# A change to a kernel

A Trainium2 kernel in raw Bass for eight cores. Each change is traced through the code before it is run; then its result is given, and at the end why.

## The inputs

From the reference program:

~~~python
kernel_name = 'mk_recurrent_d2_jaxref_1024_1cded3'
~~~

The reference program's inputs, by name, type and shape, before any split over the cores:

~~~text
L0_attn_x: float32 [8, 2048, 1024]
L0_attn_Wq: float32 [16, 64, 1024]
L0_attn_bq: float32 [16, 64]
L0_attn_Wk: float32 [16, 64, 1024]
L0_attn_bk: float32 [16, 64]
L0_attn_Wv: float32 [16, 64, 1024]
L0_attn_bv: float32 [16, 64]
L0_ffn_w_gate: float32 [2816, 1024]
L0_ffn_w_up: float32 [2816, 1024]
L0_ffn_w_down: float32 [1024, 2816]
L1_attn_norm_w: float32 [1024]
L1_attn_A_w: float32 [1024, 1024]
L1_attn_A_b: float32 [1024]
L1_attn_B_w: float32 [1024, 1024]
L1_attn_C_w: float32 [1024, 1024]
L1_attn_D_w: float32 [1024, 1024]
L1_attn_out_w: float32 [1024, 1024]
L1_attn_out_b: float32 [1024]
L1_ffn_norm_weight: float32 [1024]
L1_ffn_gate_w: float32 [8, 1024]
L1_ffn_w1: float32 [8, 2048, 1024]
L1_ffn_b1: float32 [8, 2048]
L1_ffn_w2: float32 [8, 1024, 2048]
L1_ffn_b2: float32 [8, 1024]
~~~

## The kernel

This version passes the check below. Parts that the changes do not touch are left out, as marked.

~~~python
import numpy as np
import ml_dtypes
import concourse.bass as bass
import concourse.mybir as mybir
from concourse.bass_types import AP
from concourse.bass_utils import run_bass_kernel_spmd
F32 = mybir.dt.float32
BF16 = mybir.dt.bfloat16
I32 = mybir.dt.int32
I16 = mybir.dt.int16
AF = mybir.ActivationFunctionType
ALU = mybir.AluOpType
AX = mybir.AxisListType
B, S, D = 8, 2048, 1024
NT = S // 128
# ... lines 16 to 22 left out
KB = 1024
# ... lines 24 to 42 left out
        self.which = which
# ... lines 44 to 80 left out
class _NSWrap:
# ... lines 82 to 84 left out
    def alloc_sbuf_tensor(self, name, shape, dtype, **kw):
        return self._nc.alloc_sbuf_tensor(self._pfx + name, shape, dtype, **kw)
# ... lines 87 to 96 left out
def strided_ap(t, offset, dims):
    b = t[:]
    return AP(b.tensor, b.offset + offset, [list(b.ap[0])] + [list(d) for d in dims])
def done_by(inst, ctr, n=1):
    inst.then_inc(ctr.h, n)
    return (ctr, ctr.bump(n))
def after(eng, *tokens):
    for t in tokens:
        if t is not None:
            eng.wait_ge(t[0].h, t[1])
def make_consts(nc):
    cur = [(nc.sbuf_base + 31) // 32 * 32]
    cs = {}
    def const(name, shape, dtype):
        size = 4 if dtype in (F32, I32) else 2
        for n in shape[1:]:
            size *= n
        cs[name] = nc.alloc_sbuf_tensor_at("k_" + name, shape, dtype, offset=cur[0])
        cur[0] += (size + 31) // 32 * 32
    W8 = NT * NE
    const("ident", [128, 128], BF16)
    const("identf", [128, 128], F32)
    const("negm", [128, 128], BF16)
# ... lines 120 to 125 stand in the diff
    const("bs1", [128, 12], F32)
    const("rsum", [128, 8], F32)
    const("tri", [128, 128], BF16)
    const("ones", [128, 128], BF16)
    const("b1s", [128, 128], F32)
    const("abs", [128, ND], F32)
    const("nwa", [128, ND], F32)
    const("nw2a", [128, ND], F32)
    const("gwf", [128, ND * NE], F32)
    const("gws", [128, ND * NE], BF16)
    const("rcs", [128, 2 * NE], F32)
    const("zcol", [128, 1], F32)
    const("mv", [128, 2 * NT], F32)
    for n in ("rstd", "c0", "a1", "c1", "a2", "c2", "rq", "m1", "m2", "mx", "wt1", "wt2"):
        const(n, [128, NT], F32)
    const("nn", [128, 4], F32)
    const("sq", [128, 4], F32)
    const("rr", [128, 4], F32)
    const("lg", [128, W8], F32)
    const("ps1", [128, NT], I32)
    const("ps2", [128, NT], I32)
    const("cnt", [128, 1], F32)
    const("flag", [128, 1], I32)
    return cs, cur[0]
# ... lines 150 to 156 left out
def make_l1(nc, dram, pq, cs, big, pfx="e_"):
    x_h = dram["x1"]
# ... lines 159 to 163 left out
    w2_h = dram["w2T"]
    b2_h = dram["b2_row"]
    ident, tri, ones, b1s, abs_ = (cs[n] for n in ("ident", "tri", "ones", "b1s", "abs"))
    nwa, nw2a, gwf, gws, rcs, zcol = (cs[n] for n in ("nwa", "nw2a", "gwf", "gws", "rcs",
# ... lines 168 to 174 stand in the diff
    def place(name, shape, dtype, off):
        return nc.alloc_sbuf_tensor_at(pfx + name, shape, dtype, offset=off)
    zTa = big
# ... lines 178 to 196 left out
    def gate_set(tag, goff, woff):
        gs = {}
# ... lines 199 to 203 left out
        return gs
# ... lines 205 to 216 left out
    def b3(t, n, w):
        b = t[:]
        return AP(b.tensor, b.offset, [list(b.ap[0]), [1, n], [0, w]])
    def r3(t):
        return t[:].rearrange("p (t e) -> p t e", e=NE)
    def rc3(k):
        b = rcs[:]
        return AP(b.tensor, b.offset + k * NE, [list(b.ap[0]), [0, NT], [1, NE]])
# ... lines 225 to 231 stand in the diff
                     (nw2a, "nw2_act"), (gwf, "gw_act"), (rcs, "rt_const")):
            k_con = done_by(Y.dma_start(out=t[:], in_=dram[h].ap()), p.sac, 16)
        k_tri = done_by(G.dma_start(out=tri[:], in_=dram["tri"].ap()), p.tris, 16)
# ... lines 235 to 237 left out
        k_gw = done_by(V.tensor_tensor(
            gws[:].rearrange("p (j e) -> p j e", e=NE),
            gwf[:].rearrange("p (j e) -> p j e", e=NE), b3(nw2a, ND, NE),
# ... lines 241 to 247 left out
        def norm(t, x_, k_x1, k_x1f):
            col = slice(t, t + 1)
            mean, var = mv[:, 2 * t:2 * t + 1], mv[:, 2 * t + 1:2 * t + 2]
            after(V, k_x1[t])
            V.bn_stats(bst[:, 0:6], x_[:, 0:512])
            V.bn_stats(bst[:, 6:12], x_[:, 512:1024])
# ... lines 254 to 284 stand in the diff
            after(A, k_t.get(t - 1))
            k_x1f[t] = done_by(A.activation(xr[:], x_[:], AF.Identity, bias=c2[:, col],
                                            scale=a2[:, col]), p.sed)
            after(G, k_x1f[t], k_tst.get(t - 1), k_nw2 if t == 0 else None)
            k_t[t] = done_by(G.tensor_tensor(tb[:], xr[:], nw2b[:], ALU.mult), p.pod)
            after(Y, k_t[t])
            k_tst[t] = done_by(Y.dma_start(out=dram["trow"].ap()[t * 128:(t + 1) * 128, :],
                                           in_=tb[:]), p.tst, 16)
            yield
# ... lines 294 to 296 left out
            for j in range(ND):
                inst = T.transpose(bk[:, j * 128:(j + 1) * 128],
                                   zb[:, j * 128:(j + 1) * 128], ident[:])
            k_ztr[t] = done_by(inst, p.ted)
            after(V, k_ztr[t], k_zst.get(t - 2), k_lgt.get(t - 2))
            fb_free[b] = k = done_by(V.tensor_copy(zTt[t % 2][:], bk), p.ved)
            after(Y, k)
            k_zst[t] = done_by(Y.dma_start(out=dram["z_img"].ap()[:, t * D:(t + 1) * D],
                                           in_=zTt[t % 2][:]), (p.zls, p.zst)[t % 2], 16)
            yield
# ... lines 307 to 318 left out
        l1 = L1()
        l1.norm = norm
        l1.rest = lambda k_gu, k_dn, k_xst, k_fill: rest(
            p, k_gu, k_dn, k_xst, k_fill, k_con, k_tri, k_id, k_t, k_tst, k_zst, k_lg)
        return l1
    def rest(p, k_gu, k_dn, k_xst, k_fill, k_con, k_tri, k_id, k_t, k_tst, k_zst, k_lg):
        V, A, T, G, Y = p.ve, p.se, p.te, p.gp, p.sy
# ... lines 326 to 348 left out
        def load_piece():
# ... lines 350 to 357 left out
            if i < 4:
                d_ = ring[i][:].rearrange("p (j h) -> p j h", j=ND)
                s_ = w1_h.ap()[e].rearrange("(j p) h -> p j h", p=128) \
                    [:, :, i * 512:(i + 1) * 512]
            else:
                q = i - 4
                d_ = ring[i][:].rearrange("p (j d) -> p j d", j=4)
                s_ = w2_h.ap()[e].rearrange("(j p) d -> p j d", p=128) \
                    [:, 4 * q:4 * q + 4, :]
            piece_tok[k] = done_by(G.dma_start(out=d_, in_=s_), sem, 16)
# ... lines 368 to 371 left out
        def prep_abcd(nk, gs, extra=None):
# ... lines 373 to 406 left out
        k_m = done_by(V.tensor_tensor(msk[:], oh1[:], oh2[:], ALU.add), p.ved)
# ... lines 408 to 455 left out
        k_g = {n: {} for n in "abcd"}
# ... lines 457 to 459 left out
        def abcd(nk, gs, meanwhile=None):
            wb = gs["wb"][nk % 2]
            for ch in range(4):
                r = n_ch[0] % 2
                n_ch[0] += 1
                for n, w in (("d", 3), ("b", 1), ("a", 0), ("c", 2)):
# ... lines 466 to 484 left out
                    else:
                        after(A, k_mm, k_hT.get(r))
                        if n == "a":
                            inst = A.activation(g_[:], bank[:], AF.Sigmoid,
                                                bias=abs_[:, nk:nk + 1])
# ... lines 490 to 518 left out
        k_row = {}
# ... lines 520 to 649 left out
        def gate_tile(tc, ks):
# ... lines 651 to 653 left out
            k = done_by(A.activation(g_, g_, AF.Identity, bias=c0[:, tc:tc + 1],
                                     scale=rstd[:, tc:tc + 1]), p.sed)
# ... lines 656 to 691 left out
        k_st = {}
# ... lines 693 to 701 left out
        for tc in range(NT):
# ... lines 703 to 705 left out
            k_n = done_by(A.activation(ot[r][:], xt2[r][:], AF.Identity,
                                       bias=c0[:, tc:tc + 1], scale=rstd[:, tc:tc + 1]),
                          p.sed)
            for half in range(2):
# ... lines 710 to 720 left out
                k_ps[b] = done_by(V.tensor_tensor(o_, pq[b][:], o_, ALU.add), p.ved)
            V.drain()
            after(V, k_gy[tc])
            k_m = done_by(V.tensor_tensor(ot[r][:], ot[r][:], gy[:, tc * D:(tc + 1) * D],
                                          ALU.mult), p.ved)
            after(G, k_m, k_x2[tc])
            k_x2f[tc] = done_by(G.tensor_tensor(ot[r][:], ot[r][:], xt2[r][:], ALU.add),
                                p.pod)
            after(Y, k_x2f[tc])
            k_st[tc] = done_by(Y.dma_start(out=o_h.ap()[tc * 128:(tc + 1) * 128, :],
                                           in_=ot[r][:]), p.fin[r], 16)
        after(Y, *(k_st[NT - 4 + i] for i in range(4)))
        return flag
    return start
MAGIC = 4194304.0
def make_l0(nc, dram, pq, psum, cs, big, new_l1, pfx="a_"):
    x_h = dram["x"]
    s0_h = dram["s0"]
    x1_h = dram["x1"]
    wg_h = dram["wg_img"]
    wd_h = dram["wd_img"]
# ... lines 742 to 747 stand in the diff
    xn_at = w_at + 48 * KB
    k_at = xn_at + 16 * KB
    q_at = k_at + 32 * KB
    v_at = q_at + 16 * KB
    zone = v_at + NP * NT * 130 * 2
    wT = place("wT", [128, ND * 3 * D], BF16, w_at)
    xnT = [place(f"xnT{i}", [128, ND * 512], BF16, xn_at + i * 8 * KB) for i in range(2)]
    kT = place("kT", [128, NP * S], BF16, k_at)
    qT = [place(f"qT{i}", [128, NP * 512], BF16, q_at + i * 8 * KB) for i in range(2)]
# ... lines 757 to 759 left out
    so = [place(f"so{i}", [128, 256], F32, zone + 10 * KB + i * KB) for i in range(2)]
    xt = place("xt", [128, D], F32, zone + 12 * KB)
    xnb = [place(f"xnb{i}", [128, D], BF16, zone + (16 + 2 * i) * KB) for i in range(2)]
# ... lines 763 to 771 stand in the diff
    cq = [place(f"cq{i}", [128, HW], BF16, qz + 3 * HW * 4 + i * HW * 2) for i in range(3)]
    sz = qz + 18 * HW
    sc = [place(f"sc{i}", [128, 2 * (HW // 16)], F32, sz + i * 704) for i in range(3)]
# ... lines 775 to 779 left out
    nw2b = place("nw2b", [128, D], F32, w_at + 140 * KB)
    sb = place("sb", [128, D], F32, zone)
    gb = place("gb", [128, D], F32, zone + 4 * KB)
    xr = place("xr", [128, D], F32, zone + 8 * KB)
    zTt = [place(f"zTt{i}", [128, D], BF16, zone + (12 + 2 * i) * KB) for i in range(2)]
    zb = place("zb", [128, D], BF16, zone + 16 * KB)
    tb = place("tb", [128, D], BF16, zone + 18 * KB)
    hqT = place("hqT", [128, FFN_I], BF16, zone + 20 * KB)
    def b3(ap, w):
        return AP(ap.tensor, ap.offset, [list(ap.ap[0]), list(ap.ap[1]), [0, w]])
    def narrative(p):
        V, A, T, G, Y = p.ve, p.se, p.te, p.gp, p.sy
        for t, h in ((ident, "ident"), (negm, "negm")):
            k_id = done_by(G.dma_start(out=t[:], in_=dram[h].ap()), p.gpd, 16)
        k_w = {}
        for i, (n, col) in enumerate((("q0", 0), ("k0", D), ("v0", 2 * D), ("q1", 512),
                                      ("k1", D + 512), ("v1", 2 * D + 512))):
            k_w[n] = done_by(G.dma_start(
                out=wT[:].rearrange("p (j c) -> p j c", j=ND)[:, :, col:col + 512],
                in_=dram["wqkvT"].ap().rearrange("(j p) c -> p j c", p=128)
                [:, :, col:col + 512]), p.wqs[i], 16)
            if n == "v0":
                k_bv = done_by(G.dma_start(
                    out=bvb[:], in_=dram["bv_row"].ap().partition_broadcast(128)),
                    p.bvs, 16)
        k_ld = {}
        for i in range(4):
            k_ld[i] = done_by(Y.dma_start(out=xf[i][:], in_=x_h.ap()[i * 128:(i + 1) * 128, :]),
                              p.lxs[i], 16)
# ... lines 809 to 815 stand in the diff
            s6 = bst[:, (i % 4) * 12:(i % 4) * 12 + 12]
# ... lines 817 to 838 stand in the diff
            b = 6 + fb[0] % 2
            fb[0] += 1
            after(T, fb_free.get(b))
# ... lines 842 to 847 left out
        qk_last = {}
        k_tr = {}
        k_xf = {}
        chunk_done = {}
        done = set()
        def norm_tile(i, buf):
            after(A, k_ld[i], k_st[i], k_tr.get(i - 2))
            k_xf[i] = done_by(A.activation(xnb[i % 2][:], buf[:], AF.Identity,
                                           bias=nm0[:, i:i + 1], scale=rs0[:, i:i + 1]),
                              p.sed)
        def turn_tile(i):
            c = i // 4
            b = bank()
            bk = pq[b].bitcast(BF16)
            after(T, k_xf[i], k_id if i == 0 else None)
            for j in range(ND):
                inst = T.transpose(bk[:, j * 128:(j + 1) * 128],
                                   xnb[i % 2][:, j * 128:(j + 1) * 128], ident[:])
            k_tr[i] = done_by(inst, p.ted)
            after(V, k_tr[i], chunk_done.get(c - 2))
            fb_free[b] = k_xnT[c] = done_by(V.tensor_copy(
                strided_ap(xnT[c % 2], (i % 4) * 128, [[512, ND], [1, 128]]),
                bk.rearrange("p (j c) -> p j c", j=ND)), p.ved)
        def load_xt(i):
            after(Y, k_xf[i - 1])
            k_ld[i] = done_by(Y.dma_start(out=xt[:], in_=x_h.ap()[i * 128:(i + 1) * 128, :]),
                              p.lxs[4], 16)
        def norm_chunk(c):
# ... lines 876 to 881 stand in the diff
                turn_tile(i)
                yield
        def qk_group(which, c, hp):
# ... lines 885 to 887 left out
            for j in range(ND):
# ... lines 889 to 892 left out
                if j % 2 == 1 and j < ND - 1:
                    yield
            k = done_by(inst, p.ted)
            if hp == NP - 1:
# ... lines 897 to 903 stand in the diff
            else:
                fb_free[b] = k_k[c, hp] = done_by(A.activation(
                    dst[:, hp * S + c * 512: hp * S + (c + 1) * 512], pq[b], AF.Identity,
                    bias=bks[:, hp:hp + 1], scale=1.0), p.sed)
            yield
        def v_group(c, vh, t4):
# ... lines 910 to 912 left out
            for j in range(ND):
# ... lines 914 to 916 left out
                if j % 2 == 1 and j < ND - 1:
                    yield
# ... lines 919 to 923 left out
            bv = strided_ap(bvb, vh * 512, [[128, 4], [64, 2], [1, 64]])
            dst = strided_ap(vsb, vh * 4 * NT * 130 + tc * 130,
# ... lines 926 to 928 left out
        def chunk_tasks(c):
            for half in range(2):
# ... lines 931 to 933 left out
                for t4 in range(4):
                    yield ("v", c, half, t4), v_group(c, half, t4)
        urgent = []
        tasks = []
        cur = [None, None]
        def step():
            if cur[1] is None:
                if urgent:
                    cur[0], cur[1] = urgent.pop(0)
                elif tasks:
                    cur[0], cur[1] = tasks.pop(0)
                else:
                    return False
            if next(cur[1], "end") == "end":
                done.add(cur[0])
# ... lines 949 to 951 left out
        def need(tags):
            while not all(t in done for t in tags):
                if not step():
                    assert all(t in done for t in tags), tags
        k_row = {}
# ... lines 957 to 963 stand in the diff
            after(V, src_done, k_qfree.get(sl))
            V.tensor_reduce(s_.rearrange("p (b o) -> p b o", o=1), r3,
                            axis=AX.X, op=ALU.max, apply_absolute_value=True)
            V.drain()
            yield
            V.tensor_scalar(s_, s_, 1.0 / 6.0, 1e-12, ALU.mult, ALU.max)
            V.drain()
# ... lines 971 to 997 stand in the diff
                c_.rearrange("p (b w) -> p b w", w=16), r3, b3(s_, 16), ALU.mult), p.pod)
            return k
        units = []
        for i in range(NI):
            for w in range(2):
                units.append((dram["wgu"].ap()[w * FFN_I + i * 128: w * FFN_I + (i + 1) * 128, :],
                              D, wg_h.ap()[:, (2 * i + w) * D:(2 * i + w + 1) * D]))
        for d in range(8):
            for c0, cw in ((0, 1024), (1024, 1024), (2048, 768)):
                units.append((dram["wd"].ap()[d * 128:(d + 1) * 128, c0:c0 + cw], cw,
                              wd_h.ap()[:, d * FFN_I + c0: d * FFN_I + c0 + cw]))
        k_img = {}
        def load_unit(u):
            if u < len(units):
                src, w, _ = units[u]
                after(Y, k_qfree.get(u % 3))
                k_row[u] = done_by(Y.dma_start(out=qb[u % 3][:, 0:w], in_=src),
                                   p.wls[u % 3], 16)
        k_wtr = {}
        def turn_unit(u, k):
            _, w, dst = units[u]
            b = bank()
            bk = pq[b].bitcast(BF16)
            after(T, k)
            for j in range(w // 128):
                inst = T.transpose(bk[:, j * 128:(j + 1) * 128],
                                   cq[u % 3][:, j * 128:(j + 1) * 128], ident[:])
                if j == 3:
                    yield
            k_cfree[u % 3] = done_by(inst, p.ted)
            o_ = wst[u % 2][:, 0:w]
            if u % 2:
                after(A, k_cfree[u % 3], k_img.get(u - 2))
                fb_free[b] = k = done_by(A.activation(o_, bk[:, 0:w], AF.Identity, scale=1.0),
                                         p.sed)
            else:
                after(V, k_cfree[u % 3], k_img.get(u - 2))
                fb_free[b] = k = done_by(V.tensor_copy(o_, bk[:, 0:w]), p.ved)
            after(Y, k)
            k_img[u] = done_by(Y.dma_start(out=dst, in_=o_), p.wss[u % 2], 16)
            yield
# ... lines 1039 to 1087 stand in the diff
            tasks.append((tag, t))
            need([tag])
            quant_steps(n)
        tasks.extend(first[12:])
        for c in range(1, 4):
            tasks.append((("n", c), norm_chunk(c)))
            tasks.extend(chunk_tasks(c))
        k_zero = done_by(G.memset(xqT[0][:], 0.0), p.pod)
# ... lines 1096 to 1145 left out
        def av(u):
            qt, hp, kc = loops[u]
# ... lines 1148 to 1167 left out
        def load_slice(s, k_room):
            i0, n = slices[s]
# ... lines 1170 to 1179 left out
        for u, (qt, hp, kc) in enumerate(loops):
# ... lines 1181 to 1202 left out
            k_qk[u] = qk_last[qt] = done_by(inst, p.ted)
            if kc == nkc - 1:
                qk_hp[qt, hp] = k_qk[u]
            after(A, k_qk[u], k_av.get(u - 3))
            pb = pq[b]
            k_exp[u] = done_by(A.activation(
                strided_ap(es[u % 3], off, [[512, 2], [1, 512 - off]]),
                AP(pb.tensor, pb.offset + off, [list(pb.ap[0]), [512, 2], [1, 512 - off]]),
                AF.Exp), p.sed)
            left = last_of_qt[qt] - u + 1
            open_ = sum(1 for t in tasks if t[0][1] <= qt + 1) * 4
            credit += open_ / left if qt < 3 else 0.0
# ... lines 1215 to 1218 left out
            if urgent:
                step()
            spent += 512 - off
# ... lines 1222 to 1228 stand in the diff
                if img_next[0] == 4 and hp >= 3 and ("w", 2 * sum(slices[4]) - 1) in done:
                    load_slice(4, qk_hp[3, 2])
                    img_next[0] = 5
                if img_next[0] == 5 and hp >= 6 and ("w", 2 * sum(slices[5]) - 1) in done:
# ... lines 1233 to 1236 left out
        while step():
            pass
        for s in range(img_next[0], 6):
            load_slice(s, qk_last[3])
        k_attn = k_av[len(loops) - 1]
        n_u = len(units)
        after(Y, k_attn, qk_last[3], k_img[n_u - 1], k_img[n_u - 2])
        k_wd = done_by(Y.dma_start(out=wd[:], in_=wd_h.ap()), p.wdl, 16)
        k_s0 = [k_so[n_so[0] - 1], k_so[n_so[0] - 2]]
        k_nw2 = done_by(Y.dma_start(out=nw2b[:],
# ... lines 1247 to 1253 stand in the diff
        k_h = {}
        k_hq = {}
        k_hT = {}
# ... lines 1257 to 1266 left out
        def drive(g):
            try:
                next(g)
# ... lines 1270 to 1285 stand in the diff
        def x_turn(t):
            b = bank()
            bk = pq[b].bitcast(BF16)
            after(T, k_xq[t])
            for j in range(ND):
                inst = T.transpose(bk[:, j * 128:(j + 1) * 128],
                                   cq[2][:, j * 128:(j + 1) * 128], ident[:])
            k_cfree[2] = done_by(inst, p.ted)
            after(A, k_cfree[2], k_gu.get(t - 2), k_fill if t == 0 else None)
            fb_free[b] = k_xqT[t] = done_by(A.activation(xqT[t % 2][:], bk, AF.Identity,
                                                         scale=1.0), p.sed)
        def gate_up(t, s):
            i0, n = slices[s]
            w = n * 128
            b = 2 * (s % 2)
            hf = s // 3
            after(T, k_xqT[t], k_wg[s] if t == 0 else None)
            for half in range(2):
                after(T, k_h.get((half, s % 2)))
                for j in range(ND):
                    inst = T.matmul(pq[b + half][:, 0:w], xqT[t % 2][:, j * 128:(j + 1) * 128],
                                    strided_ap(wg, (2 * i0 + half) * D + j * 128,
                                               [[2 * D, n], [1, 128]]),
                                    start=(j == 0), stop=(j == ND - 1))
                k = done_by(inst, p.ted)
                if half == 0:
                    after(A, k, k_qfree.get(hf) if s % 3 == 0 else None)
                    o0 = (i0 - 11 * hf) * 128
                    d_ = qb[hf][:, o0:o0 + w]
                    k_h[0, s % 2] = k_s = done_by(A.activation(d_, pq[b][:, 0:w], AF.Silu),
                                                  p.sed)
            k_gu[t] = k
            after(V, k, k_s)
            k_h[1, s % 2] = k_g[hf] = done_by(V.tensor_tensor(d_, pq[b + 1][:, 0:w], d_,
                                                              ALU.mult), p.ved)
        def h_turn(t, part):
            b = bank()
            bk = pq[b].bitcast(BF16)
            c0, n = ((0, 8), (8, 3), (11, 8), (19, 3))[part]
            hf = part // 2
            if t == 0 and part == 0:
                after(A, *k_zone)
            after(T, k_hq[t, hf])
            for c in range(n):
                o0 = (c0 + c - 11 * hf) * 128
                inst = T.transpose(bk[:, c * 128:(c + 1) * 128], cq[hf][:, o0:o0 + 128],
                                   ident[:])
            k_cfree[hf] = k = done_by(inst, p.ted)
            after(A, k, k_dn.get(t - 1))
# ... lines 1335 to 1341 stand in the diff
            k_sl[t] = done_by(Y.dma_start(out=sb[:], in_=s0_h.ap()[t * 128:(t + 1) * 128, :]),
                              p.sls, 16)
            after(Y, k_x1f.get(t - 2), k_xst.get(t - 2))
# ... lines 1345 to 1350 stand in the diff
                    inst = T.matmul(pq[4 + half], hqT[:, c * 128:(c + 1) * 128],
                                    strided_ap(wd, half * 4 * FFN_I + c * 128,
                                               [[FFN_I, 4], [1, 128]]),
                                    start=(c == 0), stop=(c == NI - 1))
            k_dn[t] = done_by(inst, p.ted)
            after(A, k_dn[t], k_sg.get(t - 1))
            k_gs[t] = done_by(A.activation(gb[:], psum[:, 2048:3072], AF.Silu), p.sed)
            after(V, k_gs[t], k_sl[t])
            k_sbf[t] = k = done_by(V.tensor_tensor(gb[:], gb[:], sb[:], ALU.mult), p.ved)
            after(G, k, k_x1l[t])
            k_sg[t] = k_x1[t] = done_by(G.tensor_tensor(x1t[t % 2][:], x1t[t % 2][:], gb[:],
                                                        ALU.add), p.pod)
            after(Y, k_x1[t])
# ... lines 1364 to 1406 stand in the diff
                pass
        return l1, k_gu[NT - 1], k_dn[NT - 1], k_xst, k_fill
    return narrative
def _emit_layernorm(p, xn_out, xtile, stt, eps=1e-5, out2=None):
# ... lines 1411 to 1413 left out
    p.ve.bn_aggr(stt[:, 12:14], stt[:, 0:12])
    p.ve.drain()
    p.ve.tensor_scalar(stt[:, 14:15], stt[:, 13:14], eps, None, ALU.add) \
# ... lines 1417 to 1419 left out
    p.se.activation(stt[:, 15:16], stt[:, 14:15], AF.Sqrt).then_inc(p.sed.h, 1)
    se_sq = p.sed.bump()
    p.ve.wait_ge(p.sed.h, se_sq)
    p.ve.reciprocal(stt[:, 15:16], stt[:, 15:16])
# ... lines 1424 to 1429 left out
    inst = p.se.activation(xn_out, xtile, AF.Identity,
                           bias=stt[:, 12:13], scale=stt[:, 15:16])
    if out2 is not None:
        inst = p.se.activation(out2, xtile, AF.Identity,
                               bias=stt[:, 12:13], scale=stt[:, 15:16])
    return inst
def make_l1_attn(nc, dram, pq, pfx="c_"):
    x_h = dram["x1"]
# ... lines 1438 to 1446 left out
    xt = [nc.alloc_sbuf_tensor(f"xt{i}", [128, D], F32) for i in range(2)]
# ... lines 1448 to 1469 left out
    def narrative(p):
# ... lines 1471 to 1489 left out
        for (dst, row) in ((nwb, nwr), (obb, obr)):
            for vh in range(2):
# ... lines 1492 to 1499 left out
                p.se.activation(dst[:, vh * 512:(vh + 1) * 512], bank[:],
                                AF.Identity, scale=1.0).then_inc(p.sed.h, 1)
# ... lines 1502 to 1510 left out
        for i in range(NT):
# ... lines 1512 to 1522 left out
            _emit_layernorm(p, xn1t[sl][:], xt[sl][:], stt).then_inc(p.sed.h, 1)
# ... lines 1524 to 1533 left out
            p.ve.tensor_scalar(stt[:, 1:2], stt[:, 0:1], 1.0 / D, 1e-5,
                               ALU.mult, ALU.add).then_inc(p.ved.h, 1)
            ve_ss = p.ved.bump()
            p.se.wait_ge(p.ved.h, ve_ss)
            p.se.activation(stt[:, 2:3], stt[:, 1:2], AF.Sqrt).then_inc(p.sed.h, 1)
# ... lines 1539 to 1550 left out
            p.se.activation(xn2b[sl][:], tmp[:], AF.Identity,
                            scale=stt[:, 2:3]).then_inc(p.sed.h, 1)
# ... lines 1553 to 1578 left out
        for nk in range(ND):
# ... lines 1580 to 1592 left out
            for w in range(4):
                for ch in range(4):
# ... lines 1595 to 1612 left out
                    elif w == 1:
                        p.se.activation(gb_[:, ch * 512:(ch + 1) * 512], bank[:],
                                        AF.Identity, scale=1.0).then_inc(p.sed.h, 1)
# ... lines 1616 to 1687 left out
def make_l1_ffn(nc, dram, pq, pfx="d_"):
    x_h = dram["x1"]
# ... lines 1690 to 1701 left out
    xt = [nc.alloc_sbuf_tensor(f"xt{i}", [128, D], F32) for i in range(2)]
    tmp = nc.alloc_sbuf_tensor("tmp", [128, D], F32)
    tb = [nc.alloc_sbuf_tensor(f"tb{i}", [128, D], BF16) for i in range(2)]
# ... lines 1705 to 1726 left out
    def narrative(p):
# ... lines 1728 to 1746 left out
        for vh in range(2):
# ... lines 1748 to 1753 left out
            p.se.activation(nwb[:, vh * 512:(vh + 1) * 512], bank[:],
                            AF.Identity, scale=1.0).then_inc(p.sed.h, 1)
# ... lines 1756 to 1761 left out
        for i in range(NT):
# ... lines 1763 to 1778 left out
            p.ve.tensor_scalar(stt[:, 1:2], stt[:, 0:1], 1.0 / D, 1e-6,
                               ALU.mult, ALU.add).then_inc(p.ved.h, 1)
            ve_ss = p.ved.bump()
            p.se.wait_ge(p.ved.h, ve_ss)
            p.se.activation(stt[:, 2:3], stt[:, 1:2], AF.Sqrt).then_inc(p.sed.h, 1)
# ... lines 1784 to 1795 left out
            p.se.activation(tb[sl][:], tmp[:], AF.Identity,
                            scale=stt[:, 2:3]).then_inc(p.sed.h, 1)
# ... lines 1798 to 1817 left out
        for tc in range(NT):
# ... lines 1819 to 1830 left out
            p.se.activation(gl[:, tc * NE:(tc + 1) * NE], bank[:, 0:NE],
                            AF.Identity, scale=1.0).then_inc(p.sed.h, 1)
# ... lines 1833 to 1872 left out
        for e in range(NE):
# ... lines 1874 to 1880 left out
            for q in range(4):
                sq = qsem[q % 2]
                if e >= 1:
                    p.gp.wait_ge(p.ted.h, te_hc3_prev[q * 4 + 3])
                if q >= 2:
                    p.gp.wait_ge(sq.h, sq.v)
                p.gp.dma_start(
# ... lines 1888 to 1890 left out
                    [:, :, q * 512:(q + 1) * 512]).then_inc(sq.h, 16)
# ... lines 1892 to 1901 left out
            for vh in range(2):
# ... lines 1903 to 1907 left out
                p.se.activation(b2b[:, vh * 512:(vh + 1) * 512], bank[:],
                                AF.Identity, scale=1.0).then_inc(p.sed.h, 1)
                se_b2prev = p.sed.bump()
            for hf in range(4):
# ... lines 1912 to 1914 left out
                for hc in range(NHC2):
                    if hf == 0 and hc % 4 == 0:
                        sq, qv = w1qv[hc // 4]
                        p.te.wait_ge(sq.h, qv)
# ... lines 1919 to 1942 left out
                for tr in range(4):
                    tc = hf * 4 + tr
                    for dh in range(2):
# ... lines 1946 to 1969 left out
                        p.ve.scalar_tensor_tensor(
                            a_sl, b2b[:, dh * 512:(dh + 1) * 512], ce, a_sl,
                            ALU.mult, ALU.add).then_inc(p.ved.h, 1)
# ... lines 1973 to 2039 left out
def build_fused():
# ... lines 2041 to 2057 left out
    cs, big = make_consts(nc)
    start_l1 = make_l1(nc, dram, pq, cs, big)
    layer0 = make_l0(nc, dram, pq, psum, cs, big, start_l1)
    def narrative(p):
        l1, k_gu, k_dn, k_xst, k_fill = layer0(p)
# ... lines 2063 to 2144 left out
~~~

## The check

Each version is built for the chip and then run in the instruction-level simulator with its race detector on. The run must end, and the outputs must be finite and agree with the reference within bounds. A version can fail by a data race, a semaphore race, a deadlock, NaN or inf, wrong values, a read of memory that it has not written, or a refusal by the build. The simulator fills memory that was never written with NaN and refuses most reads of bytes that still belong to an earlier tile.

## Change 1, to the kernel above

~~~diff
--- before.py
+++ after.py
@@ -120,6 +120,9 @@
     const("bqs", [128, ND], F32)
     const("bks", [128, ND], F32)
     const("mv0", [128, 2 * NT], F32)
+    const("ckb", [128, 1], F32)
+    const("ve0", [128, NT], F32)
+    const("pw", [128, 4], F32)
     const("rs0", [128, NT], F32)
     const("nm0", [128, NT], F32)
     const("bst", [128, 4 * 12], F32)
@@ -168,7 +171,7 @@
                                                       "zcol"))
     mv, bst, rstd, c0, a1, c1, a2, c2, rq = (cs[n] for n in (
         "mv", "bs1", "rstd", "c0", "a1", "c1", "a2", "c2", "rq"))
-    nn, sq, rr, lg = (cs[n] for n in ("nn", "sq", "rr", "lg"))
+    nn, sq, rr, lg, pw = (cs[n] for n in ("nn", "sq", "rr", "lg", "pw"))
     m1, m2, mx, wt1, wt2, ps1, ps2, cnt, flag = (cs[n] for n in (
         "m1", "m2", "mx", "wt1", "wt2", "ps1", "ps2", "cnt", "flag"))
     W8 = NT * NE
@@ -225,7 +228,7 @@
     def two_banks(b):
         x = pq[b]
         return AP(x.tensor, x.offset, [list(x.ap[0]), [512, 2], [1, HALF]])
-    def start(p, bank, fb_free, bufs, k_nw2, k_id):
+    def start(p, bank, fb_free, bufs, k_nw2, k_id, k_pw):
         V, A, T, G, Y = p.ve, p.se, p.te, p.gp, p.sy
         zb, zTt, tb, xr, nw2b = (bufs[n] for n in ("zb", "zTt", "tb", "xr", "nw2b"))
         for t, h in ((b1s, "b1_act"), (abs_, "ab_act"), (nwa, "nw_act"),
@@ -254,31 +257,27 @@
             V.drain()
             V.bn_aggr(mv[:, 2 * t:2 * t + 2], bst[:])
             V.drain()
-            k = done_by(V.tensor_scalar(nn[:, 0:1], var, 1e-5, None, ALU.add), p.ved)
-            after(A, k)
-            k = done_by(A.activation(sq[:, 0:1], nn[:, 0:1], AF.Sqrt), p.sed)
+            V.tensor_scalar(rr[:, 0:1], var, 1e-5, None, ALU.add)
+            V.drain()
+            V.reciprocal(sq[:, 0:1], rr[:, 0:1])
+            V.drain()
+            V.tensor_tensor(sq[:, 1:2], var, sq[:, 0:1], ALU.mult)
+            V.drain()
+            V.tensor_scalar(rr[:, 1:2], sq[:, 1:2], 1e-5, None, ALU.add)
+            V.tensor_scalar(rr[:, 2:3], sq[:, 1:2], 1e-6, None, ALU.add)
+            k = done_by(V.tensor_scalar(rr[:, 3:4], sq[:, 1:2], 1e-5, None, ALU.add), p.ved)
+            after(G, k, k_pw)
+            k = done_by(G.tensor_tensor(nn[:], rr[:], pw[:], ALU.pow), p.pod)
             yield
             after(V, k)
-            V.reciprocal(rstd[:, col], sq[:, 0:1])
+            V.tensor_copy(rstd[:, col], nn[:, 0:1])
+            V.scalar_tensor_tensor(c0[:, col], mean, -1.0, nn[:, 0:1], ALU.mult, ALU.mult)
+            V.tensor_tensor(rq[:, col], nn[:, 2:3], nn[:, 3:4], ALU.mult)
+            V.tensor_tensor(a1[:, col], nn[:, 0:1], nn[:, 1:2], ALU.mult)
+            V.tensor_tensor(a2[:, col], nn[:, 0:1], nn[:, 2:3], ALU.mult)
             V.drain()
-            V.scalar_tensor_tensor(c0[:, col], mean, -1.0, rstd[:, col], ALU.mult, ALU.mult)
-            V.tensor_tensor(rr[:, 2:3], var, rstd[:, col], ALU.mult)
-            V.drain()
-            V.tensor_tensor(rr[:, 2:3], rr[:, 2:3], rstd[:, col], ALU.mult)
-            V.drain()
-            V.tensor_scalar(nn[:, 2:3], rr[:, 2:3], 1e-5, None, ALU.add)
-            k = done_by(V.tensor_scalar(nn[:, 3:4], rr[:, 2:3], 1e-6, None, ALU.add), p.ved)
-            after(A, k)
-            k = done_by(A.activation(sq[:, 2:4], nn[:, 2:4], AF.Sqrt), p.sed)
-            yield
-            after(V, k)
-            V.reciprocal(rr[:, 0:2], sq[:, 2:4])
-            V.drain()
-            V.tensor_tensor(rq[:, col], rr[:, 1:2], sq[:, 2:3], ALU.mult)
-            V.tensor_tensor(a1[:, col], rstd[:, col], rr[:, 0:1], ALU.mult)
-            V.tensor_tensor(c1[:, col], c0[:, col], rr[:, 0:1], ALU.mult)
-            V.tensor_tensor(a2[:, col], rstd[:, col], rr[:, 1:2], ALU.mult)
-            k = done_by(V.tensor_tensor(c2[:, col], c0[:, col], rr[:, 1:2], ALU.mult), p.ved)
+            V.tensor_tensor(c1[:, col], c0[:, col], nn[:, 1:2], ALU.mult)
+            k = done_by(V.tensor_tensor(c2[:, col], c0[:, col], nn[:, 2:3], ALU.mult), p.ved)
             after(A, k, k_ztr.get(t - 1))
             k_z = done_by(A.activation(zb[:], x_[:], AF.Identity, bias=c1[:, col],
                                        scale=a1[:, col]), p.sed)
@@ -742,6 +741,7 @@
     def place(name, shape, dtype, off):
         return nc.alloc_sbuf_tensor_at(pfx + name, shape, dtype, offset=off)
     ident, identf, negm = cs["ident"], cs["identf"], cs["negm"]
+    ckb, ve0, pw = cs["ckb"], cs["ve0"], cs["pw"]
     bqs, bks = cs["bqs"], cs["bks"]
     mv0, rs0, nm0, bst, rsum = cs["mv0"], cs["rs0"], cs["nm0"], cs["bst"], cs["rsum"]
     w_at = big
@@ -763,9 +763,6 @@
     wst = [place(f"wst{i}", [128, D], BF16, zone + (20 + 2 * i) * KB) for i in range(2)]
     bvb = place("bvb", [128, D], BF16, zone + 24 * KB)
     xf = [place(f"xf{i}", [128, D], F32, zone + 4 * i * KB) for i in range(3)] + [xt]
-    xg = [place(f"xg{i}", [128, D], F32, [xn_at + 8 * KB, xn_at + 12 * KB,
-                                          q_at + 8 * KB, q_at + 12 * KB][i])
-          for i in range(4)]
     HW = FFN_I // 2
     qz = zone + 26 * KB
     qb = [place(f"qb{i}", [128, HW], F32, qz + i * HW * 4) for i in range(3)]
@@ -809,7 +806,9 @@
         for t, h in ((bqs, "bq_act"), (bks, "bk_act"), (identf, "ident")):
             k_con = done_by(Y.dma_start(out=t[:], in_=dram[h].ap()), p.lxc, 16)
         k_one = done_by(V.memset(strided_ap(vsb, 64, [[65, 2 * NP * NT], [1, 1]]), 1.0), p.ved)
-        k_bn = {}
+        V.memset(pw[:, 0:3], -0.5)
+        V.memset(pw[:, 3:4], 0.5)
+        k_ckb = done_by(V.memset(ckb[:], 1.2 * MAGIC), p.ved)
         k_st = {}
         def bn(i, buf):
             after(V, k_ld[i])
@@ -817,22 +816,18 @@
             V.bn_stats(s6[:, 0:6], buf[:, 0:512])
             V.bn_stats(s6[:, 6:12], buf[:, 512:1024])
             V.drain()
-            k_bn[i] = done_by(V.bn_aggr(mv0[:, 2 * i:2 * i + 2], s6), p.ved)
-        def coefficients(i0, n):
-            c = slice(i0, i0 + n)
-            var = strided_ap(mv0, 2 * i0 + 1, [[2, n]])
-            mean = strided_ap(mv0, 2 * i0, [[2, n]])
+            V.bn_aggr(mv0[:, 2 * i:2 * i + 2], s6)
             V.drain()
-            k = done_by(V.tensor_scalar(rs0[:, c], var, 1e-5, None, ALU.add), p.ved)
-            after(A, k)
-            k = done_by(A.activation(nm0[:, c], rs0[:, c], AF.Sqrt), p.sed)
+            k = done_by(V.tensor_scalar(ve0[:, i:i + 1], mv0[:, 2 * i + 1:2 * i + 2], 1e-5,
+                                        None, ALU.add), p.ved)
+            after(G, k, k_ckb)
+            k = done_by(G.tensor_tensor(rs0[:, i:i + 1], ve0[:, i:i + 1], pw[:, 0:1],
+                                        ALU.pow), p.pod)
+            yield
             after(V, k)
-            V.reciprocal(rs0[:, c], nm0[:, c])
-            V.drain()
-            k = done_by(V.scalar_tensor_tensor(nm0[:, c], mean, -1.0, rs0[:, c],
-                                               ALU.mult, ALU.mult), p.ved)
-            for i in range(i0, i0 + n):
-                k_st[i] = k
+            k_st[i] = done_by(V.scalar_tensor_tensor(
+                nm0[:, i:i + 1], mv0[:, 2 * i:2 * i + 1], -1.0, rs0[:, i:i + 1],
+                ALU.mult, ALU.mult), p.ved)
         fb = [0]
         fb_free = {}
         def bank():
@@ -876,6 +871,11 @@
             for i in range(4 * c, 4 * c + 4):
                 load_xt(i)
                 yield
+                g = bn(i, xt)
+                next(g)
+                yield
+                yield
+                next(g, None)
                 norm_tile(i, xt)
                 yield
                 yield
@@ -897,7 +897,7 @@
                 chunk_done[c] = k
             after(A, k, k_con)
             if which == "q":
-                after(A, qk_last.get(c - 2), k_bn[NT - 1] if c == 1 else None)
+                after(A, qk_last.get(c - 2))
                 fb_free[b] = k_q[c, hp] = done_by(A.activation(
                     dst[:, hp * 512:(hp + 1) * 512], pq[b], AF.Identity,
                     bias=bqs[:, hp:hp + 1], scale=0.125), p.sed)
@@ -957,7 +957,7 @@
         k_cfree = {}
         k_qfree = {}
         def quant_v(src_done, sl, w):
-            q_, c_, s_ = qb[sl][:, 0:w], cq[sl][:, 0:w], sc[sl]
+            q_, s_ = qb[sl][:, 0:w], sc[sl]
             nb = w // 16
             s_, r_ = s_[:, 0:nb], s_[:, nb:2 * nb]
             r3 = q_.rearrange("p (b w) -> p b w", w=16)
@@ -971,27 +971,26 @@
             V.reciprocal(r_, s_)
             V.drain()
             yield
-            V.tensor_tensor(r3, r3, b3(r_, 16), ALU.mult)
-            V.drain()
-            yield
-            after(V, k_cfree.get(sl))
+            return done_by(V.tensor_tensor(r3, r3, b3(r_, 16), ALU.mult), p.ved)
+        def quant_c(k, sl, w, on_scalar):
+            q_, c_ = qb[sl][:, 0:w], cq[sl][:, 0:w]
+            if on_scalar:
+                after(A, k, k_cfree.get(sl))
+                k = done_by(A.activation(c_, q_, AF.Square, scale=831.9), p.sed)
+                after(A, k)
+                return done_by(A.activation(c_, c_, AF.Identity, bias=ckb[:], scale=1.0), p.sed)
+            after(V, k, k_cfree.get(sl))
             hi = q_.bitcast(I16)
             hi = AP(hi.tensor, hi.offset + 1, [list(hi.ap[0]), [2, w]])
             V.tensor_scalar(c_.bitcast(I16), hi, 0x7F80, None, ALU.bitwise_and)
             V.drain()
-            k = done_by(V.tensor_scalar(c_, c_, 1.0, 1.5 * MAGIC, ALU.max, ALU.mult), p.ved)
-            return k
-        def quant_g(k, sl, w, on_vector=False):
+            return done_by(V.tensor_scalar(c_, c_, 1.0, 1.5 * MAGIC, ALU.max, ALU.mult), p.ved)
+        def quant_g(k, sl, w):
             q_, c_, s_ = qb[sl][:, 0:w], cq[sl][:, 0:w], sc[sl][:, 0:w // 16]
             r3 = q_.rearrange("p (b w) -> p b w", w=16)
-            if on_vector:
-                after(V, k)
-                k = done_by(V.tensor_tensor(q_, q_, c_, ALU.add), p.ved)
-                after(G, k)
-            else:
-                after(G, k)
-                k = done_by(G.tensor_tensor(q_, q_, c_, ALU.add), p.pod)
-                after(G, k)
+            after(V, k)
+            k = done_by(V.tensor_tensor(q_, q_, c_, ALU.add), p.ved)
+            after(G, k)
             k = done_by(G.tensor_tensor(q_, q_, c_, ALU.subtract), p.pod)
             after(G, k)
             k_qfree[sl] = k = done_by(G.tensor_tensor(
@@ -1039,49 +1038,56 @@
         def quant_units():
             load_unit(0)
             load_unit(1)
-            pend = []
-            for u in range(len(units)):
+            k_c = {}
+            k_m = {}
+            for u in range(len(units) + 1):
+                g = iter(())
+                if u < len(units):
+                    w = units[u][1]
+                    g = quant_v(k_row[u], u % 3, w)
+                    next(g)
+                    yield
+                    next(g)
+                if u >= 1:
+                    k_m[u - 1] = quant_g(k_c[u - 1], (u - 1) % 3, units[u - 1][1])
                 load_unit(u + 2)
-                if u >= 3:
-                    need([("w", u - 3)])
-                if len(pend) == 2:
-                    v, k = pend.pop(0)
-                    urgent.append((("w", v), turn_unit(v, k)))
-                g = quant_v(k_row[u], u % 3, units[u][1])
-                while True:
-                    try:
-                        next(g)
-                    except StopIteration as e:
-                        k = e.value
-                        break
+                if u >= 2:
+                    urgent.append((("w", u - 2), turn_unit(u - 2, k_m[u - 2])))
+                yield
+                if u < len(units):
+                    k = finish(g)
                     yield
-                k = quant_g(k, u % 3, units[u][1], on_vector=(u % 3 == 1))
-                pend.append((u, k))
-                yield
-            for v, k in pend:
-                urgent.append((("w", v), turn_unit(v, k)))
-                yield
+                    if u >= 3:
+                        need([("w", u - 3)])
+                    k_c[u] = quant_c(k, u % 3, w, on_scalar=(u % 3 != 0))
+                    yield
+            u = len(units) - 1
+            urgent.append((("w", u), turn_unit(u, k_m[u])))
+            yield
+        def finish(g):
+            while True:
+                try:
+                    next(g)
+                except StopIteration as e:
+                    return e.value
         quant = quant_units()
-        q_total = len(units) * 5 + 2
+        q_total = len(units) * 4 + 2
         q_done = [0]
         def quant_steps(n):
             while q_done[0] < n:
                 q_done[0] += 1
                 if next(quant, "end") == "end":
                     q_done[0] = 10 ** 6
+        gs = [bn(i, xf[i]) for i in range(4)]
         for i in range(4):
-            bn(i, xf[i])
-        coefficients(0, 4)
-        for i in range(4):
-            norm_tile(i, xf[i])
-            turn_tile(i)
-        for i in range(4, NT):
-            after(Y, k_bn.get(i - 4) if i >= 8 else None)
-            k_ld[i] = done_by(Y.dma_start(out=xg[i % 4][:],
-                                          in_=x_h.ap()[i * 128:(i + 1) * 128, :]),
-                              p.lxg[i % 4], 16)
-            bn(i, xg[i % 4])
-        coefficients(4, 12)
+            next(gs[i])
+            if i:
+                next(gs[i - 1], None)
+                norm_tile(i - 1, xf[i - 1])
+                turn_tile(i - 1)
+        next(gs[3], None)
+        norm_tile(3, xf[3])
+        turn_tile(3)
         after(T, k_con)
         first = list(chunk_tasks(0))
         for n, (tag, t) in enumerate(first[:12]):
@@ -1222,7 +1228,7 @@
             quant_steps(int(q0_ + (q_total - q0_) * min(1.0, spent / (total * 0.97))))
             if u >= 1:
                 av(u - 1)
-            if qt == 3:
+            if qt == 3 and ("v", 3, 1, 3) in done:
                 while img_next[0] < 4 and ("w", 2 * sum(slices[img_next[0]]) - 1) in done:
                     load_slice(img_next[0], chunk_done[3])
                     img_next[0] += 1
@@ -1247,7 +1253,7 @@
                                     in_=dram["normw2_row"].ap().partition_broadcast(128)),
                         p.lxc, 16)
         k_zone = k_s0 + [k_img[n_u - 1], k_img[n_u - 2], k_ev["po"], k_sf[0]]
-        l1 = new_l1(p, bank, fb_free, dict(zb=zb, zTt=zTt, tb=tb, xr=xr, nw2b=nw2b), k_nw2, k_id)
+        l1 = new_l1(p, bank, fb_free, dict(zb=zb, zTt=zTt, tb=tb, xr=xr, nw2b=nw2b), k_nw2, k_id, k_ckb)
         k_xq = {}
         k_xqT = {}
         k_g = {}
@@ -1270,16 +1276,13 @@
             except StopIteration as e:
                 return e.value
             return None
-        def finish(g):
-            while True:
-                try:
-                    next(g)
-                except StopIteration as e:
-                    return e.value
         def x_load(t):
-            after(Y, k_qfree.get(2))
-            k_ld[t] = done_by(Y.dma_start(out=qb[2][:, 0:D],
-                                          in_=x_h.ap()[t * 128:(t + 1) * 128, :]), p.xls, 16)
+            if t < NT:
+                after(Y, k_qfree.get(2))
+                k_ld[t] = done_by(Y.dma_start(out=qb[2][:, 0:D],
+                                              in_=x_h.ap()[t * 128:(t + 1) * 128, :]),
+                                  p.xls, 16)
+        def x_norm(t):
             after(A, k_ld[t])
             k_xf[t] = done_by(A.activation(qb[2][:, 0:D], qb[2][:, 0:D], AF.Identity,
                                            bias=nm0[:, t:t + 1], scale=rs0[:, t:t + 1]), p.sed)
@@ -1335,7 +1338,7 @@
             fb_free[b] = k_hT[t] = done_by(A.activation(
                 hqT[:, c0 * 128:(c0 + n) * 128], bk[:, 0:n * 128], AF.Identity, scale=1.0),
                 p.sed)
-        def down(t):
+        def down_loads(t):
             after(Y, k_sbf.get(t - 1))
             if t == 0:
                 after(Y, *k_zone)
@@ -1345,6 +1348,7 @@
             k_x1l[t] = done_by(Y.dma_start(out=x1t[t % 2][:],
                                            in_=x_h.ap()[t * 128:(t + 1) * 128, :]),
                                p.x1l[t % 2], 16)
+        def down(t):
             after(T, k_hT[t], k_wd if t == 0 else None, k_gs.get(t - 1))
             for half in range(2):
                 for c in range(NI):
@@ -1364,43 +1368,55 @@
             k_xst[t] = done_by(Y.dma_start(out=x1_h.ap()[t * 128:(t + 1) * 128, :],
                                            in_=x1t[t % 2][:]), p.x1w[t % 2], 16)
         x_load(0)
-        k_xq[0] = quant_g(finish(quant_v(k_xf[0], 2, D)), 2, D)
+        x_norm(0)
+        k_xq[0] = quant_g(quant_c(finish(quant_v(k_xf[0], 2, D)), 2, D, False), 2, D)
+        x_load(1)
         x_turn(0)
         for t in range(NT + 2):
-            live, prev = t < NT, 0 <= t - 1 < NT
-            qx, kx = iter(()), None
-            if t + 1 < NT:
-                x_load(t + 1)
-                qx = quant_v(k_xf[t + 1], 2, D)
+            live, prev, more = t < NT, 0 <= t - 1 < NT, t + 1 < NT
             nrm = iter(())
             if 0 <= t - 2 < NT:
                 nrm = l1.norm(t - 2, x1t[t % 2], k_x1, k_x1f)
-            for s in range(3):
-                if live:
-                    gate_up(t, s)
-                if s == 0 and prev:
-                    h_turn(t - 1, 0)
-                    h_turn(t - 1, 1)
-                next(nrm, None)
-                if t + 1 < NT and kx is None:
-                    kx = drive(qx)
-            if t + 1 < NT:
-                if kx is None:
-                    kx = finish(qx)
-                k_xq[t + 1] = quant_g(kx, 2, D, on_vector=True)
+            if more:
+                x_norm(t + 1)
             if live:
-                k_hq[t, 0] = quant_g(finish(quant_v(k_g[0], 0, HW)), 0, HW)
-            for s in range(3, 6):
-                if live:
-                    gate_up(t, s)
-                next(nrm, None)
-            if t + 1 < NT:
+                gate_up(t, 0)
+            if prev:
+                h_turn(t - 1, 0)
+                h_turn(t - 1, 1)
+            if more:
+                qx = quant_v(k_xf[t + 1], 2, D)
+                next(qx)
+            if live:
+                gate_up(t, 1)
+            next(nrm, None)
+            if more:
+                kc = quant_c(finish(qx), 2, D, True)
+            if live:
+                gate_up(t, 2)
+            if more:
+                k_xq[t + 1] = quant_g(kc, 2, D)
+                x_load(t + 2)
+            next(nrm, None)
+            if live:
+                q0 = quant_v(k_g[0], 0, HW)
+                next(q0)
+                gate_up(t, 3)
+                kc0 = quant_c(finish(q0), 0, HW, True)
+                gate_up(t, 4)
+                k_hq[t, 0] = quant_g(kc0, 0, HW)
+            if prev:
+                down_loads(t - 1)
+            next(nrm, None)
+            if live:
+                gate_up(t, 5)
+            if more:
                 x_turn(t + 1)
             if prev:
                 h_turn(t - 1, 2)
                 h_turn(t - 1, 3)
             if live:
-                k_hq[t, 1] = quant_g(finish(quant_v(k_g[1], 1, HW)), 1, HW)
+                k_hq[t, 1] = quant_g(quant_c(finish(quant_v(k_g[1], 1, HW)), 1, HW, True), 1, HW)
             if prev:
                 down(t - 1)
             for _ in nrm:
~~~

### Trace

1. Inventory in diff order.
- `make_consts`: adds `ckb` [128,1], `ve0` [128,16], `pw` [128,4], all F32.
- `make_l1`: binds `pw`; `start` takes `k_pw`.
- `norm`: two Sqrt activations become one GpSimd `ALU.pow` on `rr`, `pw` into `nn`; one yield is lost.
- `make_l0`: binds the consts; `xg` is removed.
- `bn` becomes a generator with its own pow; `coefficients` and `k_bn` go.
- `norm_chunk` runs `bn` on `xt`; `qk_group` loses the `k_bn` wait.
- `quant_v` is shortened; `quant_c` is new with a ScalarE form; `quant_g` always adds on VectorE.
- `quant_units` is reordered; `q_total` is 4 per unit; the prologue is staggered.
- `load_slice` gets a guard on `("v", 3, 1, 3)`.
- `x_load`/`x_norm` and `down_loads`/`down` are split; the main loop is reordered.

2. Space and new names. Growth is 32+64+32 = 128 bytes. `sbuf_base` and the tail allocations are left out, so the total cannot be formed. `pw` is written by `V.memset(pw[:, 0:3], -0.5)` and `V.memset(pw[:, 3:4], 0.5)`, followed by the `ckb` memset carrying `k_ckb`. The VectorE queue is strict FIFO, and `after(G, k, k_ckb)` waits on the last of the three; `k` is a still later `ved` count. Operands of the pow are SBUF F32 of equal shape: [128,4] in `norm`, [128,1] in `bn`. GpSimd touches no PSUM here. Whether its tensor_tensor accepts pow, the Trainium skill does not say; this stays as residual doubt.

3. `norm` values. `rr0` = var+1e-5, `sq0` = 1/rr0, `sq1` = var/(var+1e-5), which equals the old var·rstd². `rr1`, `rr2`, `rr3` are sq1 plus 1e-5, 1e-6, 1e-5. With exponents -0.5,-0.5,-0.5,0.5, `nn` holds rstd, the first rsqrt, the second rsqrt, and a square root. `rq` = nn2·nn3 matches the old `rr[:, 1:2] * sq[:, 2:3]`. `a1`, `a2`, `c1`, `c2` match too. `c1` reads `c0` behind a `V.drain()`, and each step of the `rr`/`sq` chain has a drain.

4. `norm` reuse. Can tile t+1 overwrite `rr` while GpSimd reads it? VectorE passed `after(V, k)` on tile t's pow before it got there. Can GpSimd overwrite `nn` early? It waits for tile t+1's last `rr` write, behind VectorE's reads and drains. ScalarE waits on the `c2` token, which follows `a1`, `a2`, `c1`.

5. `bn`, prologue. i=0: `next(gs[0])` issues stats, aggregate, `ve0`, pow. i=1: `next(gs[1])`, then `next(gs[0], None)` sets `k_st[0]`, then `norm_tile(0)` reads it. The last is closed by `next(gs[3], None)`. `norm_tile` reads `rs0`, written by GpSimd, through `k_st[i]`, whose VectorE instruction came after a wait on that pow.

6. `bn` in chunks. For i=4, `load_xt(4)` waits `k_xf[3]`; `xf[3]` is `xt`. Is VectorE's read of `xt` finished as well? `k_xf[3]` follows `k_st[3]`, which follows the stats. Middle, i=9, and last, i=15, have the same chain, so `lxs[4]` never has two loads in flight and both its waiters have passed before the next increment. Every i in 4..15 gets `k_st` before `x_norm` needs it.

7. Removed `xg`. It overlay `xnT[1]` and `qT[1]`; the `k_bn[NT - 1]` wait protected `qT[1]` against reads of those tiles. No reader remains, so that wait has nothing left to guard.

8. Does the quantiser still round to the same grid? Scaled q lies within ±6. The old c is 1.5·2^22, 2^23 or 2^24, with sum spacing 0.5, 1, 2. The new c is 692,058·q² + 5,033,165. It crosses 2^23 at q² = 4.848, |q| = 2.202; both spacings yield 2 anywhere in 1.75..2.25. It crosses 2^24 at q² = 16.97, |q| = 4.119; both yield 4 in 3.5..4.5. At 6 it is 29.9 million, under 2^25. The bf16 rounding of the square and of c moves the crossings by about 0.02. Where c rounds to exactly 2^23 and q is negative, the sum drops to spacing 0.5: -2.21 gives -2, still right. At exactly 2^24, -4.13 gives -4. Ties fall alike since c is a large even multiple of the spacing. The values hold.

9. `quant_c` ordering. Square waits `k` (VectorE's scaled write) and `k_cfree`; the second activation waits the first's `sed` count before reading `c_`. `ckb` is covered because `k` is a `ved` count above `k_ckb`. The VectorE form waits `k`, replacing the removed drain. `quant_g`'s add waits the ScalarE token, so the write to `q_` follows Square's read. The GpSimd subtract waits VectorE.

10. `quant_units` by hand. u=0: `quant_v(0)`, `load_unit(2)`, `quant_c(0)`. u=1: `quant_g(0)` sets `k_qfree[0]`, then `load_unit(3)` waits for it. u=2: `quant_g(1)`, `load_unit(4)` into slot 1, `turn_unit(0)` queued. u=3: `need([("w", 0)])` precedes `quant_c(3)` writing `cq[0]`, and that turn is queued. Yields: `quant_v` has two, consumed by two `next(g)`; `finish` returns the token. That gives 4 per unit, one at u=len, one at the end, matching `len(units) * 4 + 2`. The last turn is queued before that last yield, and `while step()` drains it. `k_img[n_u - 1]` exists.

11. The guard: `chunk_done[3]` might be missing now that tasks are longer. `("v", 3, 1, 3)` is a real tag from `chunk_tasks(3)`, the last in its order, and the leftover loop loads the remaining slices with `qk_last[3]`.

12. Main loop, slot 2. Before it, `x_load(1)` waits `k_qfree[2]` of tile 0. t=0: `x_norm(1)`, `quant_v`, `quant_c`, `quant_g`, then `x_load(2)` on the new `k_qfree[2]`. t=14: `x_load(16)` is stopped by `t < NT`. t=15: `more` is false. `cq[2]` rewriting waits `k_cfree[2]` from `x_turn(t)`. Slot 0: `quant_v(k_g[0], ...)` comes after `gate_up(t, 2)`, and `cq[0]` waits for `h_turn(t-1, 1)`. Slot 1 comes after `gate_up(t, 5)` and `h_turn(t-1, 3)`.

13. Earlier `down_loads`. At iteration t it writes `x1t[(t-1)%2]`; `norm(t-2)` reads the other buffer. It waits `k_x1f[t-3]` and `k_xst[t-3]`, both set in the previous iteration since `for _ in nrm` exhausts the generator. `sb` waits `k_sbf[t-2]`, whose instruction waited `k_sl[t-2]`, so `sls` is ordered. At t=1, `k_zone` is waited first. Iteration 16 loads tile 15; iteration 17 loads nothing.

14. Could a queue block? Every token in printed changed code is made by an instruction emitted earlier, also where GpSimd interleaves pow and `quant_g`. `need` inside `quant_units` runs only tasks and urgent turns, neither of which advances the quant generator.

15. Weighing. No fault was found. The riskiest new access is the in-place ScalarE pair on `cq` with `ckb`, closed by `after(A, k, k_cfree.get(sl))` and the inner `after(A, k)`. Remaining doubts are pow on GpSimd and 128 bytes of unseen headroom. The forecast is that the version passes.

Verdict before the run: it passes the check (chance of passing: 82 in 100).

### Result

The version passed the check. It also gave the right result on a Trainium2 chip.

## Why change 1 passed

A near version failed with a data race:

~~~text
RaceCondition: Single-core race (core 0)
WRITE(a_wg_191) without proper synchronization with prior op READ(a_wT_158) which is PE instruction #2349, but this WRITE is only synchronized with PE instructions through #2348. The current op is SDMA packets on HWDGE queue of SP (qSPDynamicHW) engines 0,1,2,3,4,5,6,7,8,9,10,11,12,13,14,15 (#150 on engine 0).
Prior Instruction I-6269 :  PE Matmult out=[dt.float32@psum_set+3584:[[4096, 128], [1, 512]]] in=[dt.bfloat16@a_wT_158_set+2560:[[24576, 128], [1, 512]], dt.bfloat16@a_xnT1_160_set+384:[[4096, 128], [1, 128]]] start_tensor_calc=True stop_tensor_calc=False tile_size=(128, 128) tile_position=(0, 0) 
[cut]
~~~

From that version to this one:

~~~diff
--- before.py
+++ after.py
@@ -1229,5 +1229,5 @@
             if u >= 1:
                 av(u - 1)
-            if qt == 3:
+            if qt == 3 and ("v", 3, 1, 3) in done:
                 while img_next[0] < 4 and ("w", 2 * sum(slices[img_next[0]]) - 1) in done:
                     load_slice(img_next[0], chunk_done[3])
~~~

The easiest place to break was `load_slice(img_next[0], chunk_done[3])`, which starts an SP DMA into `wg` while attention still interleaves with chunk 3's projections. The near version's message names that pair: a write of `a_wg_191` against a Matmult reading `a_wT_158` at element 2560 and `a_xnT1_160` at 384. Column 2560 is `2 * D + 512`, the second V half. Offset 384 is 3·128, the fourth row tile. With start True and stop False this is the first matmul of `("v", 3, 1, 3)`. The DMA was ordered only through PE #2348, one instruction short of that group.

So the token in `chunk_done[3]` was not absent but too early; where the V groups set it is left out. Each tile in `norm_chunk` now has two more yields, 24 over chunks 1 to 3, and the `quant_units` steps changed as well. Likely this left the last V group unfinished when the early loads began.

The only differing line, `if qt == 3 and ("v", 3, 1, 3) in done:`, holds back the early loads until that last generator of `chunk_tasks(3)` has ended. Slices still unloaded after the loops wait on `qk_last[3]`, after `while step()` has emptied the tasks. The rule comes from the message: a write over bytes that PE reads must be synchronized with PE instructions through that read, or through a later one. The chip run of this version also gave the right result.

The trace in hindsight. The forecast was right. Step 11 met the deciding line but asked only whether `chunk_done[3]` "might be missing"; the near run shows a token that existed and was too early, and the step never named the overlap of `wg` with `wT`. Step 15 ranked the `cq` pair riskiest instead.

Step 13 is false in "both set in the previous iteration": `k_x1f[t-3]` is, but `k_xst[t-3]` comes from `down(t-3)`, called in iteration t-2. Step 8's "by about 0.02" holds as a rounded bound: half-ulp roundings of the square and of c move the crossings down by at most about 0.008 at 2.202 and 0.011 at 4.119, and for negative q, where c rounds down to the power of two, up by at most about 0.013 and 0.017.

The result settles the doubts on GpSimd `ALU.pow` and on the 128 bytes. Step 11 also rested on left-out V-group lines.

To carry over. When a change adds yields to interleaved generators, check at each point that reads a "last so far" token such as `chunk_done[3]` that the final reader has already been emitted, not merely that the entry exists.
